# A change to a kernel

A Trainium2 kernel in raw Bass. Each change is traced through the code before it is run; then its result is given, and at the end why.

## The inputs

From the reference program:

~~~python
kernel_name = 'mk_xattn_seq_d1_seqx_r8_237627'
_drawn_inputs = setup_inputs
def setup_inputs(seed: int=0):
    np.random.seed(seed)
    _w = jnp.asarray
    def _rec_inputs():
        import jax
        import jax.numpy as jnp
        _rk = jax.random.key(seed)
        x = -0.0002928 + 1 * jax.random.normal(jax.random.fold_in(_rk, 1), (64, 64, 256), jnp.float32)
        _lenS = 64 - jax.random.randint(jax.random.fold_in(_rk, 7), (64,), 0, max(1, 64 // 4) + 1, jnp.int32)
        _lenS2 = 64 - jax.random.randint(jax.random.fold_in(_rk, 8), (64,), 0, max(1, 64 // 4) + 1, jnp.int32)
        _ctx_2048P = jax.random.normal(jax.random.fold_in(_rk, 11), (64, 16, 256), jnp.float32)
        _ctx_2048c = jax.random.dirichlet(jax.random.fold_in(_rk, 511), 0.3 * jnp.ones((16,), jnp.float32), (64, 64))
        _ctx_2048t = jnp.einsum('bsk,bkd->bsd', _ctx_2048c, _ctx_2048P)
        _ctx_2048t = _ctx_2048t * jax.lax.rsqrt(jnp.mean(jnp.square(_ctx_2048t)) + 1e-12) * 0.953939
        ctx_2048 = -1.39393e-06 + 0.999914 * (_ctx_2048t + 0.3 * jax.random.normal(jax.random.fold_in(_rk, 611), (64, 64, 256), jnp.float32))
        return (x, ctx_2048)
    x, ctx_2048 = _rec_inputs()
    def _L0_xattn_setup():
        import jax, jax.numpy as jnp
        import numpy as np
        N, C, S, S2, H, CTX = (4, 64, 256, 256, 8, 64)
        EPS = 1e-05
        key = jax.random.key(seed)
        ks = jax.random.split(key, 6)
        sd = lambda fan: 1.0 / np.sqrt(fan)
        return {'input': jax.random.normal(ks[0], (N, C, S), jnp.float32), 'context': jax.random.normal(ks[1], (N, CTX, S2), jnp.float32), 'gamma': jnp.ones((C,), jnp.float32), 'beta': jnp.zeros((C,), jnp.float32), 'Wq': jax.random.normal(ks[2], (C * H, C), jnp.float32) * sd(C), 'bq': jnp.zeros((C * H,), jnp.float32), 'Wkv': jax.random.normal(ks[3], (C * H * 2, CTX), jnp.float32) * sd(CTX), 'bkv': jnp.zeros((C * H * 2,), jnp.float32), 'Wo': jax.random.normal(ks[4], (C, C * H), jnp.float32) * sd(C * H), 'bo': jnp.zeros((C,), jnp.float32)}
    _L0_xattn_all = _L0_xattn_setup()
    _L0_xattn_in = {k: v for k, v in _L0_xattn_all.items() if k in ('gamma', 'beta', 'Wq', 'bq', 'Wkv', 'bkv', 'Wo', 'bo')}
    del _L0_xattn_all
    return {'x': x, 'ctx_2048': ctx_2048, 'L0_xattn_gamma': _L0_xattn_in['gamma'], 'L0_xattn_beta': _L0_xattn_in['beta'], 'L0_xattn_Wq': _L0_xattn_in['Wq'], 'L0_xattn_bq': _L0_xattn_in['bq'], 'L0_xattn_Wkv': _L0_xattn_in['Wkv'], 'L0_xattn_bkv': _L0_xattn_in['bkv'], 'L0_xattn_Wo': _L0_xattn_in['Wo'], 'L0_xattn_bo': _L0_xattn_in['bo']}
def setup_inputs(seed=0):
    import zlib
    import numpy as np
    out = dict(_drawn_inputs(seed))
    spreads = {'L0_xattn_gamma': (1.0, 0.2),
     'L0_xattn_beta': (0.0, 0.1),
     'L0_xattn_bq': (0.0, 0.1),
     'L0_xattn_bkv': (0.0, 0.1),
     'L0_xattn_bo': (0.0, 0.1)}
    factors = {}
    for name, (base, spread) in spreads.items():
        noise = np.random.default_rng([zlib.crc32(name.encode()), seed]).standard_normal(out[name].shape)
        drawn = base * np.exp(spread * noise) if base else spread * noise
        out[name] = jnp.asarray(drawn.astype(out[name].dtype))
    for name, factor in factors.items():
        out[name] = (out[name] * factor).astype(out[name].dtype)
    return out
~~~

## The kernel

This version passes the check below. Parts that the changes do not touch are left out, as marked.

~~~python
from contextlib import ExitStack
import concourse.bass as bass
from concourse import mybir
F32 = mybir.dt.float32
F32R = mybir.dt.float32r
ALU = mybir.AluOpType
ACT = mybir.ActivationFunctionType
AX = mybir.AxisListType
B, C, S = 64, 64, 256
K, CK = 256, 64
H = 8
EPS = 1e-5
SCALE = float(C) ** -0.5
PS = 2
NPAIR = B // PS
UNITS = PS * H
# ... lines 17 to 55 stand in the diff
    def shift(self, n):
        return Pair(self.j, self.c + n)
    def exists(self):
        return not isinstance(self.j, int) or 0 <= self.c < NPAIR
    def first(self):
        return isinstance(self.j, int) and self.c == 0
    def parity(self):
        return self.c % 2
    def count(self, per_pair, k):
        return self.j * (2 * per_pair) + (per_pair * self.c + k)
    def dma_count(self, k):
        return self.j * 16 + 16 * (self.c // 2 + k)
    def rows(self):
        return self.j * (2 * PS) + PS * self.c
def of_step(pair, item):
    return (pair.shift(item // UNITS), item % UNITS)
def work(pair, order):
    for at, kind, item in in_order(order):
        owner = pair.shift(-int(at // UNITS))
        if owner.exists():
            yield kind, item, owner
def wait(eng, sem, value):
    if not isinstance(value, int) or value > 0:
        eng.wait_ge(sem, value)
def on_both_halves(vector):
    return vector.unsqueeze(0).broadcast_to([2, C])
# ... lines 82 to 84 left out
    with eng.Fori(0, (NPAIR - 2) // 2) as j:
        steps(Pair(j, 1))
        steps(Pair(j, 2))
    steps(Pair(0, NPAIR - 1))
    steps(Pair(0, NPAIR))
def build(nc, x, ctx, gamma, beta, Wq, bq, Wkv, bkv, Wo, bo, out):
    stack = ExitStack()
    with stack:
        def sb(name, shape, dt=F32):
            return stack.enter_context(nc.sbuf_tensor(name, shape, dt))
        def pb(name, shape):
            return stack.enter_context(nc.psum_tensor(name, shape, F32))
        def sem(name):
            return stack.enter_context(nc.semaphore(name))
        wq2 = sb("wq2", [128, HP, 2, C])
        wk = sb("wk", [128, HP, CK])
        wv2 = sb("wv2", [128, HP, 2, CK])
        wo = sb("wo", [C, H * C])
        bq_col = sb("bq_col", [128, HP])
        bv_col = sb("bv_col", [128, HP])
        bo2 = sb("bo2", [128, 1])
        gamma2 = sb("gamma2", [128, 1])
        beta_col = sb("beta_col", [C, 1])
# ... lines 108 to 121 stand in the diff
        minus_half = sb("minus_half", [128, PS])
        x2 = [sb(f"x2_{i}", [128, PS, S]) for i in range(2)]
        c2 = [sb(f"c2_{i}", [128, PS, K]) for i in range(2)]
        x_res = [sb(f"x_res_{i}", [128, S]) for i in range(2)]
        moments = sb("moments", [128, PS, 6])
        mean_var = sb("mean_var", [128, PS, 2])
        mean = sb("mean", [128, PS])
        centred = sb("centred", [128, PS])
        squared = sb("squared", [128, PS])
        spread = sb("spread", [128, PS])
# ... lines 132 to 151 stand in the diff
        qk_loaded = sem("qk_loaded")
        weights_loaded = sem("weights_loaded")
        x_loaded = [sem(f"x_loaded_{i}") for i in range(2)]
        c_loaded = [sem(f"c_loaded_{i}") for i in range(2)]
        x_res_loaded = [sem(f"x_res_loaded_{i}") for i in range(2)]
        y_free = [sem(f"y_free_{i}") for i in range(2)]
        consts_ready = sem("consts_ready")
        w_mm = sem("w_mm")
        w_act = sem("w_act")
        w_dve = sem("w_dve")
        moments_ready = sem("moments_ready")
        mean_var_ready = sem("mean_var_ready")
        mean_summed = sem("mean_summed")
        centred_ready = sem("centred_ready")
        squared_ready = sem("squared_ready")
        spread_ready = sem("spread_ready")
        var_summed = sem("var_summed")
# ... lines 169 to 182 stand in the diff
        recip_ready = sem("recip_ready")
        probs_ready = sem("probs_ready")
        probs_turned = sem("probs_turned")
        probs_t_act = sem("probs_t_act")
        probs_t_dve = sem("probs_t_dve")
        values_summed = sem("values_summed")
        values_ready = sem("values_ready")
        attended = sem("attended")
        y_ready = sem("y_ready")
        ACT_EVACS = [u for u in range(UNITS) if u not in DVE_EVACS]
        def probs_t_wait(eng, pair, unit):
            if unit in DVE_EVACS:
                order = sorted(DVE_EVACS)
                wait(eng, probs_t_dve, pair.count(len(order), order.index(unit) + 1))
            else:
                wait(eng, probs_t_act, pair.count(len(ACT_EVACS), ACT_EVACS.index(unit) + 1))
        qk_weights = [(gamma2[:, :], on_both_halves(gamma))] + [
            (wq2[:, :, i, :], Wq.rearrange("(p r) c -> r p c", r=128)) for i in range(2)]
        out_weights = [(wo[:, :], Wo), (bv_col[:, :], bkv[H * C:2 * H * C].rearrange("(p r) -> r p", r=128)),
                       (bo2[:, :], on_both_halves(bo))]
        k_weights = [(wk[:, :, :], Wkv[0:H * C, :].rearrange("(p r) c -> r p c", r=128))]
        v_weights = [(beta_col[:, :], beta.unsqueeze(1)), (bq_col[:, :], bq.rearrange("(p r) -> r p", r=128))] + [
            (wv2[:, :, i, :], Wkv[H * C:2 * H * C, :].rearrange("(p r) c -> r p c", r=128)) for i in range(2)]
        QK_DMAS = len(qk_weights) + len(k_weights)
        OTHER_DMAS = len(out_weights) + len(v_weights)
        def load_weights(eng, weights, loaded):
            for dst, src in weights:
                eng.dma_start(dst, src, allow_slow_non_contiguous=True).then_inc(loaded, 16)
        block = stack.enter_context(nc.Block())
        @block.sync
        def _(sync):
            def load_x(pair, row):
                p = pair.parity()
                src = x[bass.ds(row, PS), :, :].rearrange("s c q -> c s q")
                for half in range(2):
                    sync.dma_start(x2[p][64 * half:64 * half + 64, :, :], src).then_inc(x_loaded[p], 16)
            def load_c(pair, row):
                p = pair.parity()
                src = ctx[bass.ds(row, PS), :, :].rearrange("s c q -> c s q")
                for half in range(2):
                    sync.dma_start(c2[p][64 * half:64 * half + 64, :, :], src).then_inc(c_loaded[p], 16)
            load_x(Pair(0, 0), 0)
            for p in range(2):
                sync.sem_inc(y_free[p], 16)
            load_weights(sync, k_weights, qk_loaded)
            load_c(Pair(0, 0), 0)
            load_weights(sync, v_weights, weights_loaded)
            load_x(Pair(0, 1), 2)
            load_c(Pair(0, 1), 2)
# ... lines 232 to 266 stand in the diff
                steps(Pair(j, 1))
                steps(Pair(j, 2))
            for c in range(NPAIR - 3, NPAIR + 1):
                steps(Pair(0, c))
            for p in range(2):
                sync.wait_ge(y_free[p], 16 * (NPAIR // 2 + 1))
        @block.tensor
        def _(pe):
            def query_key_products():
# ... lines 276 to 282 stand in the diff
                for p in range(HP):
                    mm = pe.transpose(turned[0][:, C * p:C * p + C], wo[:, 128 * p:128 * p + 128], ident[0:64, 0:64])
                mm.then_inc(w_mm, 1)
                pe.wait_ge(w_act, 3)
                for p in range(HP):
                    pe.matmul(turned[1][:, p:p + 1], qk[0:64, 2 * p:2 * p + 2, :], beta_col[:, :], start=True, stop=True)
                for p in range(HP):
                    for r in (0, 64):
# ... lines 291 to 300 stand in the diff
                                   wv2[r:r + 64, h // 2, :, :], wo_t2[r:r + 64, h // 2, 0, :], start=True, stop=True)
                mm.then_inc(w_mm, 1)
                for p in range(HP):
# ... lines 304 to 345 stand in the diff
                if owner.exists():
                    probs_t_wait(pe, owner, v)
                for kt in range(KT):
                    for qt in range(QT):
# ... lines 350 to 383 stand in the diff
                wait(pe, spread_ready, pair.count(1, 1))
                pe.matmul(misc[:, PS:2 * PS], ones[:, :], spread[:, :], start=True, stop=True
                          ).then_inc(var_summed, 1)
            def steps(pair):
                for kind, item, owner in work(pair, PE_ORDER):
                    if kind == "proj" and owner.first():
                        if item == 0:
# ... lines 391 to 404 stand in the diff
                        sum_spreads(owner)
            pe.wait_ge(consts_ready, 4)
            walk(pe, steps)
        @block.scalar
        def _(act):
            def query_key_steps():
                act.wait_ge(qk_loaded, 16 * QK_DMAS)
# ... lines 412 to 426 stand in the diff
                    act.copy(u_t[:, i::2, :], turned[i][:, 0:HP * C].rearrange("r (p c) -> r p c", p=HP)
                             ).then_inc(w_act, 1)
            def copy_turned(pair, unit):
# ... lines 430 to 466 stand in the diff
                        copy_turned(owner, item)
                    else:
                        copy_values(owner, item)
            load_weights(act, qk_weights, qk_loaded)
            load_weights(act, out_weights, weights_loaded)
            walk(act, steps)
        @block.vector
        def _(dve):
            def query_key_steps():
# ... lines 476 to 523 stand in the diff
                for s in range(PS):
                    dve.bn_stats(moments[:, s, :], x2[p][:, s, :]).then_inc(moments_ready, 1)
            def channel_mean_var(pair):
                for s in range(PS):
                    dve.bn_aggr(mean_var[:, s, :], moments[:, s, :]).then_inc(mean_var_ready, 1)
            def channel_spread(pair):
                wait(dve, mean_summed, pair.count(1, 1))
                dve.tensor_copy(mean[:, :], misc[:, 0:PS]).then_inc(centred_ready, 1)
                dve.tensor_tensor(centred[:, :], mean_var[:, :, 0], misc[:, 0:PS], ALU.subtract
                                  ).then_inc(centred_ready, 1)
                wait(dve, centred_ready, pair.count(2, 2))
                dve.tensor_tensor(squared[:, :], centred[:, :], centred[:, :], ALU.mult).then_inc(squared_ready, 1)
                wait(dve, squared_ready, pair.count(1, 1))
                dve.tensor_tensor(spread[:, :], squared[:, :], mean_var[:, :, 1], ALU.add).then_inc(spread_ready, 1)
            def sample_variance(pair):
                wait(dve, var_summed, pair.count(1, 1))
                dve.tensor_scalar(variance[:, :], misc[:, PS:2 * PS], EPS, None, ALU.add).then_inc(variance_ready, 1)
# ... lines 541 to 573 stand in the diff
                        row_max(owner, item)
                    elif kind == "recip":
                        reciprocal(owner, item)
                    elif kind == "moments":
                        channel_moments(owner)
                        wait(dve, moments_ready, owner.count(2, 2))
                    elif kind == "mean_var":
                        channel_mean_var(owner)
                    elif kind == "spread":
                        channel_spread(owner)
                    elif kind == "sample_var":
# ... lines 585 to 592 stand in the diff
        @block.gpsimd
        def _(pool):
            pool.memset(ident[:, :], 0.0).then_inc(consts_ready, 1)
            pool.memset(ones[:, :], 1.0 / 128).then_inc(consts_ready, 1)
            pool.memset(minus_half[:, :], -0.5).then_inc(consts_ready, 1)
            pool.wait_ge(consts_ready, 3)
            pool.affine_select(out=ident[:, :], in_=ident[:, :], compare_op=ALU.not_equal, fill=1.0, base=0,
                               pattern=[[-1, 128]], channel_multiplier=1).then_inc(consts_ready, 1)
            def divide(pair, unit):
                wait(pool, recip_ready, pair.count(UNITS, unit + 1))
                p = probs[:, unit % PROBS, :, :]
                pool.tensor_tensor(p, p, recip[:, unit, :].unsqueeze(2).broadcast_to([128, QT, K]), ALU.mult
                                   ).then_inc(probs_ready, 1)
# ... lines 606 to 641 stand in the diff
    import numpy as np
    import concourse.bacc as bacc
    from concourse.bass_utils import run_bass_kernel_spmd
    nc = bacc.Bacc("TRN2", target_bir_lowering=False, num_devices=1)
    arrays, args = {}, []
    for name in _INS:
        a = np.ascontiguousarray(inputs[name])
        arrays[f"in_{name}"] = a
        args.append(nc.dram_tensor(f"in_{name}", a.shape, mybir.dt.from_np(a.dtype), kind="ExternalInput").ap())
    args.append(nc.dram_tensor("out", (B, C, S), F32, kind="ExternalOutput").ap())
    build(nc, *args)
    r = run_bass_kernel_spmd(nc, [arrays], core_ids=[0])
    return r.results[0]["out"]
~~~

## The check

Each version is built for the chip and then run in the instruction-level simulator with its race detector on. The run must end, and the outputs must be finite and agree with the reference within bounds. A version can fail by a data race, a semaphore race, a deadlock, NaN or inf, wrong values, a read of memory that it has not written, or a refusal by the build. The simulator fills memory that was never written with NaN and refuses most reads of bytes that still belong to an earlier tile.

## Change 1, to the kernel above

~~~diff
--- before.py
+++ after.py
@@ -17,39 +17,41 @@
 QT = S // 128
 KT = K // 128
 HP = H // 2
-FILL_BANKS = 4
+FILL_PAIRS = 2
 PT_BANKS = 2
 PROBS = 8
 PROBS_T = 8
 DVE_EVACS = frozenset(range(0, UNITS, 2))
 def every(kind, at, count, distance=1.0):
     return [(at + distance * i, kind, i) for i in range(count)]
-PROJ, VALUES, DISTANCE = -8.57, -4.16, 1.87
-PE_ORDER = (every("scores", -3.69, UNITS) + every("proj", PROJ, HP, 4) + every("turn", 1.26, UNITS)
-            + every("attend", 4.1, H, PS) + every("values", VALUES, PS * KT, DISTANCE)
+STEPS = UNITS // 2
+SCORES, PROJ, VALUES = -4.4, -9.2, -6.3
+PE_ORDER = (every("scores", SCORES, STEPS, 2) + every("proj", PROJ, HP // 2, 4) + every("turn", 1.26, UNITS)
+            + every("attend", 6.1, HP, 4) + every("values", VALUES, KT, 4)
             + [(-13.42, "mean", 0), (-11.99, "var", 0)])
-ACT_ORDER = (every("t_hi", PROJ + 0.21, HP, 4) + every("exp", -2.39, UNITS)
+ACT_ORDER = (every("t_even", PROJ + 0.4, HP // 2, 4) + every("exp", -2.39, UNITS)
              + [work for work in every("copy", 1.27, UNITS) if work[2] not in DVE_EVACS]
-             + every("values", VALUES + 0.38, PS * KT, DISTANCE))
-DVE_ORDER = (every("t_lo", PROJ + 1.08, HP, 4) + every("max", -3.24, UNITS) + every("recip", -1.98, UNITS)
+             + every("values", VALUES + 0.5, KT, 4))
+DVE_ORDER = (every("t_odd", PROJ + 0.6, HP // 2, 4) + every("max", -3.24, UNITS) + every("recip", -1.98, UNITS)
              + [work for work in every("copy", 0.93, UNITS) if work[2] in DVE_EVACS]
              + [(-15.75, "moments", 0), (-14.01, "mean_var", 0), (-13.2, "spread", 0),
-                (-12.47, "sample_var", 0), (-11.46, "norm", 0), (-7.73, "c_hi", 0), (18.63, "result", 0)])
-POOL_ORDER = every("divide", -1.67, UNITS) + [(-12.79, "root", 0), (-11.54, "x_lo", 0), (-7.21, "c_lo", 0)]
-SYNC_ORDER = (every("t_hi", PROJ + 0.21 + 0.5, HP, 4) + every("t_lo", PROJ + 1.08 + 1.0, HP, 4)
-              + [(-11.46 + 1.0, "load_x", 0), (-7.21 + 2.0, "load_c", 0), (8.5, "residual", 0),
-                 (18.63 + 1.0, "store", 0)])
+                (-12.47, "sample_var", 0), (-11.46, "norm", 0), (20.63, "result", 0)])
+POOL_ORDER = every("divide", -1.67, UNITS) + [(-12.79, "root", 0)]
+SYNC_ORDER = [(-11.46 + 1.0, "load_x", 0), (SCORES + 2 * STEPS - 0.5, "load_c", 0), (10.5, "residual", 0),
+              (20.63 + 1.0, "store", 0)]
 def in_order(order):
     return sorted(order, key=lambda work: work[0] % UNITS)
 _kinds = [_kind for _, _kind, _ in in_order(DVE_ORDER)]
 assert _kinds[(_kinds.index("moments") + 1) % len(_kinds)] != "mean_var"
-FILLS = [(_kind, _item, _at) for _at, _kind, _item in in_order(PE_ORDER) if _kind in ("scores", "proj")]
+FILLS = [(_kind, _item, _at) for _at, _kind, _item in in_order(PE_ORDER) if _kind in ("scores", "proj", "values")]
 NFILL = len(FILLS)
-assert NFILL % FILL_BANKS == 0
+assert NFILL % FILL_PAIRS == 0
 def fill_of(kind, item):
     return [f[:2] for f in FILLS].index((kind, item))
-def bank_of(kind, item):
-    return fill_of(kind, item) % FILL_BANKS
+def banks_of(kind, item):
+    return fill_of(kind, item) % FILL_PAIRS
+def unit_of(head, sample):
+    return 4 * (head // 2) + 2 * sample + head % 2
 class Pair:
     def __init__(self, j, c):
         self.j, self.c = j, c
@@ -108,14 +110,10 @@
         gamma_scaled = sb("gamma_scaled", [128, 1])
         qk = sb("qk", [128, H, CK])
         qk_gamma = sb("qk_gamma", [128, H, CK])
-        w_straight = sb("w_straight", [128, H, CK], F32R)
-        w_crossed = sb("w_crossed", [128, H, CK], F32R)
         d_part = sb("d_part", [128, HP])
         d_col = sb("d_col", [128, HP])
         wo_t2 = sb("wo_t2", [128, HP, 2, C])
         u_t = sb("u_t", [128, H, C])
-        u_straight = sb("u_straight", [128, H, C], F32R)
-        u_crossed = sb("u_crossed", [128, H, C], F32R)
         out_bias = sb("out_bias", [128, 1])
         ident = sb("ident", [128, 128])
         ones = sb("ones", [128, 128])
@@ -132,20 +130,15 @@
         variance = sb("variance", [128, PS])
         rstd = sb("rstd", [128, PS])
         xhat = [sb(f"xhat_{i}", [128, PS, S]) for i in range(2)]
-        x_stack = [sb(f"x_stack_{i}", [128, PS, S], F32R) for i in range(2)]
-        c_straight = [sb(f"c_straight_{i}", [128, PS, K], F32R) for i in range(2)]
-        c_crossed = [sb(f"c_crossed_{i}", [128, PS, K], F32R) for i in range(2)]
         values = [sb(f"values_{i}", [128, PS, KT, H, C]) for i in range(2)]
-        t_up = sb("t_up", [128, HP, PS, S], F32R)
-        t_low = sb("t_low", [128, HP, PS, S], F32R)
-        t_stack = sb("t_stack", [128, H, PS, S], F32R)
+        t = sb("t", [128, HP, PS, S])
         neg_max = sb("neg_max", [128, UNITS, QT])
         denom = sb("denom", [128, UNITS, QT])
         recip = sb("recip", [128, UNITS, QT])
         probs = sb("probs", [128, PROBS, QT, K])
         probs_t = sb("probs_t", [128, PROBS_T, KT, S])
         y = [sb(f"y_{i}", [128, S]) for i in range(2)]
-        fill = [pb(f"fill_{i}", [128, 512]) for i in range(FILL_BANKS)]
+        fill = [pb(f"fill_{i}", [128, 2, 512]) for i in range(FILL_PAIRS)]
         turned = [pb(f"turned_{i}", [128, 512]) for i in range(PT_BANKS)]
         out_bank = pb("out_bank", [128, 512])
         misc = pb("misc", [128, 512])
@@ -169,14 +162,9 @@
         variance_ready = sem("variance_ready")
         rstd_ready = sem("rstd_ready")
         xhat_ready = sem("xhat_ready")
-        x_hi_ready = sem("x_hi_ready")
-        x_stack_ready = sem("x_stack_ready")
-        c_hi_ready = sem("c_hi_ready")
-        c_lo_ready = sem("c_lo_ready")
         projected = sem("projected")
-        t_hi_ready = sem("t_hi_ready")
-        t_lo_ready = sem("t_lo_ready")
-        t_stacked = [sem(f"t_stacked_{i}") for i in range(HP)]
+        t_even_ready = sem("t_even_ready")
+        t_odd_ready = sem("t_odd_ready")
         scored = sem("scored")
         max_ready = sem("max_ready")
         exp_ready = sem("exp_ready")
@@ -232,35 +220,24 @@
             def steps(pair):
                 rows = {}
                 for kind, item, owner in work(pair, SYNC_ORDER):
-                    if kind not in ("t_hi", "t_lo"):
-                        row = (owner.shift(2) if kind.startswith("load") else owner).rows()
-                        rows[kind] = row if isinstance(row, int) else sync.snap(row)
+                    row = (owner.shift(2) if kind.startswith("load") else owner).rows()
+                    rows[kind] = row if isinstance(row, int) else sync.snap(row)
                 for kind, item, owner in work(pair, SYNC_ORDER):
                     p = owner.parity()
                     if kind == "load_x" and owner.shift(2).exists():
                         wait(sync, xhat_ready, owner.count(2, 2))
                         load_x(owner.shift(2), rows[kind])
                     elif kind == "load_c" and owner.shift(2).exists():
-                        wait(sync, c_lo_ready, owner.count(2, 2))
+                        wait(sync, scored, owner.count(STEPS, STEPS))
                         load_c(owner.shift(2), rows[kind])
                     elif kind == "residual":
-                        wait(sync, attended, owner.count(H, 1 - H))
+                        wait(sync, attended, owner.count(HP, 1 - HP))
                         sync.dma_start(x_res[p][:, :], x[bass.ds(rows[kind], PS), :, :].rearrange("s c q -> (s c) q")
                                        ).then_inc(x_res_loaded[p], 16)
                     elif kind == "store":
                         wait(sync, y_ready, owner.count(1, 1))
                         sync.dma_start(out[bass.ds(rows[kind], PS), :, :].rearrange("s c q -> (s c) q"),
                                        y[p][:, :]).then_inc(y_free[p], 16)
-                    elif kind == "t_hi":
-                        wait(sync, t_hi_ready, owner.count(HP, item + 1))
-                        for o in range(2):
-                            sync.dma_start(t_stack[0:64, 2 * item + o, :, :].bitcast(F32),
-                                           t_up[64 * o:64 * o + 64, item, :, :].bitcast(F32)).then_inc(t_stacked[item], 16)
-                    elif kind == "t_lo":
-                        wait(sync, t_lo_ready, owner.count(HP, item + 1))
-                        for o in range(2):
-                            sync.dma_start(t_stack[64:128, 2 * item + o, :, :].bitcast(F32),
-                                           t_low[64 * o:64 * o + 64, item, :, :].bitcast(F32)).then_inc(t_stacked[item], 16)
             for c in (-1, 0):
                 steps(Pair(0, c))
             with sync.Fori(0, (NPAIR - 4) // 2) as j:
@@ -276,7 +253,7 @@
                 pe.wait_ge(qk_loaded, 16 * QK_DMAS)
                 for h in range(H):
                     r = 64 * (h % 2)
-                    mm = pe.matmul(fill[h % 2][:, CK * (h // 2):CK * (h // 2) + CK],
+                    mm = pe.matmul(fill[0][:, h % 2, CK * (h // 2):CK * (h // 2) + CK],
                                    wq2[r:r + 64, h // 2, :, :], wk[r:r + 64, h // 2, :], start=True, stop=True)
                 mm.then_inc(w_mm, 1)
                 pe.wait_ge(weights_loaded, 16 * OTHER_DMAS)
@@ -291,10 +268,10 @@
                         mm = pe.matmul(turned[1][r:r + 64, HP + p:HP + p + 1], wk[r:r + 64, p, :],
                                        bq_col[r:r + 64, p:p + 1], start=True, stop=True)
                 mm.then_inc(w_mm, 1)
-                pe.wait_ge(w_dve, 4)
+                pe.wait_ge(w_dve, 1)
             def output_value_products():
-                pe.wait_ge(w_act, 6)
-                pe.wait_ge(w_dve, 6)
+                pe.wait_ge(w_act, 5)
+                pe.wait_ge(w_dve, 3)
                 for h in range(H):
                     r = 64 * (h % 2)
                     mm = pe.matmul(turned[h % 2][:, C * (h // 2):C * (h // 2) + C],
@@ -304,42 +281,60 @@
                     mm = pe.matmul(out_bank[:, 0:1], wo_t2[:, p, :, :], bv_col[:, p:p + 1],
                                    start=(p == 0), stop=(p == HP - 1))
                 mm.then_inc(w_mm, 1)
-            def free_bank(pair, k):
-                k -= FILL_BANKS
+            def free_banks(pair, k):
+                k -= FILL_PAIRS
                 if k < 0:
                     pair, k = pair.shift(-1), k + NFILL
                 kind, item, step = FILLS[k]
                 owner = pair.shift(-int(step // UNITS))
                 if owner.exists():
                     if kind == "scores":
-                        wait(pe, exp_ready, owner.count(UNITS, item + 1))
+                        wait(pe, exp_ready, owner.count(UNITS, 2 * item + 2))
+                    elif kind == "proj":
+                        wait(pe, t_even_ready, owner.count(HP // 2, item + 1))
+                        wait(pe, t_odd_ready, owner.count(HP // 2, item + 1))
                     else:
-                        wait(pe, t_lo_ready, owner.count(HP, item + 1))
-            def scores(pair, v, bank):
-                h, s, p = v // PS, v % PS, pair.parity()
+                        wait(pe, values_ready, owner.count(KT, item + 1))
+            def scores(pair, step, banks):
+                hp, s, p = step // PS, step % PS, pair.parity()
                 for qt in range(QT):
-                    lhs = t_stack[:, h, s, 128 * qt:128 * qt + 128]
-                    dst = bank[:, K * qt:K * qt + K]
-                    pe.matmul(dst, lhs, c_straight[p][:, s, :], start=True, stop=False)
-                    mm = pe.matmul(dst, lhs, c_crossed[p][:, s, :], start=False, stop=True)
+                    for o in range(2):
+                        r = 64 * o
+                        mm = pe.matmul(banks[:, o, K * qt:K * qt + K], t[r:r + 64, hp, s, 128 * qt:128 * qt + 128],
+                                       c2[p][r:r + 64, s, :], start=True, stop=True)
                 mm.then_inc(scored, 1)
-            def project(pair, hp, bank):
-                xs = x_stack[pair.parity()][:, :, :]
-                pe.matmul(bank[:, :], w_straight[:, 2 * hp:2 * hp + 2, :], xs, start=True, stop=False)
-                pe.matmul(bank[:, :], w_crossed[:, 2 * hp:2 * hp + 2, :], xs, start=False, stop=True).then_inc(projected, 1)
-            def fill_bank(pair, kind, item, owner):
+            def project(pair, i, banks):
+                for o in range(2):
+                    r = 64 * o
+                    hp = 2 * i + o
+                    mm = pe.matmul(banks[:, o, :], qk_gamma[r:r + 64, 2 * hp:2 * hp + 2, :],
+                                   xhat[pair.parity()][r:r + 64, :, :], start=True, stop=True)
+                mm.then_inc(projected, 1)
+            def make_values(pair, kt, banks):
+                for s in range(PS):
+                    r = 64 * s
+                    mm = pe.matmul(banks[:, s, :], c2[pair.parity()][r:r + 64, s, 128 * kt:128 * kt + 128],
+                                   u_t[r:r + 64, :, :], start=True, stop=True)
+                mm.then_inc(values_summed, 1)
+            def fill_banks(pair, kind, item, owner):
                 k = fill_of(kind, item)
-                free_bank(pair, k)
+                free_banks(pair, k)
+                banks = fill[k % FILL_PAIRS]
                 if kind == "scores":
+                    if item % (2 * PS) == 0:
+                        wait(pe, t_even_ready, owner.count(HP // 2, item // (2 * PS) + 1))
+                        wait(pe, t_odd_ready, owner.count(HP // 2, item // (2 * PS) + 1))
+                    scores(owner, item, banks)
+                elif kind == "proj":
                     if item == 0:
-                        wait(pe, c_lo_ready, owner.count(2, 2))
-                    if item % (2 * PS) == 0:
-                        wait(pe, t_stacked[item // (2 * PS)], owner.count(64, 64))
-                    scores(owner, item, fill[k % FILL_BANKS])
+                        wait(pe, xhat_ready, owner.count(2, 2))
+                    project(owner, item, banks)
                 else:
                     if item == 0:
-                        wait(pe, x_stack_ready, owner.count(1, 1))
-                    project(owner, item, fill[k % FILL_BANKS])
+                        wait(pe, c_loaded[owner.parity()], owner.dma_count(1) * 2)
+                        if owner.first():
+                            pe.wait_ge(w_act, 7)
+                    make_values(owner, item, banks)
             def turn_probs(pair, unit):
                 wait(pe, probs_ready, pair.count(UNITS, unit + 1))
                 owner, v = of_step(pair, unit - PT_BANKS)
@@ -350,34 +345,22 @@
                         mm = pe.transpose(turned[unit % PT_BANKS][:, S * kt + 128 * qt:S * kt + 128 * qt + 128],
                                           probs[:, unit % PROBS, qt, 128 * kt:128 * kt + 128], ident[:, :])
                 mm.then_inc(probs_turned, 1)
-            def attend(pair, h):
-                units = [PS * h + s for s in range(PS)]
-                for unit in units:
+            def attend(pair, hp):
+                for unit in range(4 * hp, 4 * hp + 4):
                     probs_t_wait(pe, pair, unit)
-                if h == 0:
-                    wait(pe, values_ready, pair.count(PS * KT, PS * KT))
+                if hp == 0:
+                    wait(pe, values_ready, pair.count(KT, KT))
                     wait(pe, y_ready, pair.count(1, 0))
-                for kt in range(KT):
-                    for s in range(PS):
-                        mm = pe.matmul(out_bank[64 * s:64 * s + 64, 0:S], values[pair.parity()][:, s, kt, h, :],
-                                       probs_t[:, units[s] % PROBS_T, kt, :],
-                                       start=(h == 0 and kt == 0), stop=(h == H - 1 and kt == KT - 1))
+                for h in (2 * hp, 2 * hp + 1):
+                    for kt in range(KT):
+                        for s in range(PS):
+                            mm = pe.matmul(out_bank[64 * s:64 * s + 64, 0:S], values[pair.parity()][:, s, kt, h, :],
+                                           probs_t[:, unit_of(h, s) % PROBS_T, kt, :],
+                                           start=(h == 0 and kt == 0), stop=(h == H - 1 and kt == KT - 1))
                 mm.then_inc(attended, 1)
-            def make_values(pair, i):
-                s, kt = i // KT, i % KT
-                if i == 0:
-                    wait(pe, c_lo_ready, pair.count(2, 2))
-                    wait(pe, variance_ready, pair.count(1, 1))
-                    if pair.first():
-                        pe.wait_ge(w_dve, W_DVE)
-                else:
-                    wait(pe, values_ready, pair.count(PS * KT, i))
-                lhs = c_straight[pair.parity()][:, s, 128 * kt:128 * kt + 128]
-                pe.matmul(misc[:, :], lhs, u_straight[:, :, :], start=True, stop=False)
-                pe.matmul(misc[:, :], lhs, u_crossed[:, :, :], start=False, stop=True).then_inc(values_summed, 1)
             def sum_means(pair):
                 wait(pe, mean_var_ready, pair.count(2, 2))
-                wait(pe, values_ready, pair.count(PS * KT, 0))
+                wait(pe, variance_ready, pair.count(1, 0))
                 pe.matmul(misc[:, 0:PS], ones[:, :], mean_var[:, :, 0], start=True, stop=True
                           ).then_inc(mean_summed, 1)
             def sum_spreads(pair):
@@ -391,14 +374,12 @@
                             query_key_products()
                         elif item == 1:
                             output_value_products()
-                    if kind in ("scores", "proj"):
-                        fill_bank(pair, kind, item, owner)
+                    if kind in ("scores", "proj", "values"):
+                        fill_banks(pair, kind, item, owner)
                     elif kind == "turn":
                         turn_probs(owner, item)
                     elif kind == "attend":
                         attend(owner, item)
-                    elif kind == "values":
-                        make_values(owner, item)
                     elif kind == "mean":
                         sum_means(owner)
                     else:
@@ -412,15 +393,13 @@
                 act.mul(gamma_scaled[:, :], gamma2[:, :], SCALE).then_inc(w_act, 1)
                 act.wait_ge(w_mm, 1)
                 for i in range(2):
-                    act.copy(qk[:, i::2, :], fill[i][:, 0:HP * CK].rearrange("r (p c) -> r p c", p=HP)
+                    act.copy(qk[:, i::2, :], fill[0][:, i, 0:HP * CK].rearrange("r (p c) -> r p c", p=HP)
                              ).then_inc(w_act, 1)
-                act.wait_ge(w_dve, 1)
-                act.copy(w_crossed[:, :, :], qk_gamma[:, :, :]).then_inc(w_act, 1)
                 act.wait_ge(w_mm, 2)
                 for i in range(2):
                     act.copy(wo_t2[:, :, i, :], turned[0][:, 0:HP * C].rearrange("r (p c) -> r p c", p=HP)
                              ).then_inc(w_act, 1)
-                act.wait_ge(w_dve, 6)
+                act.wait_ge(w_dve, 3)
             def output_value_steps():
                 act.wait_ge(w_mm, 4)
                 for i in range(2):
@@ -430,37 +409,38 @@
                 wait(act, probs_turned, pair.count(UNITS, unit + 1))
                 owner, older = of_step(pair, unit - PROBS_T)
                 if owner.exists():
-                    wait(act, attended, owner.count(H, older // PS + 1))
+                    wait(act, attended, owner.count(HP, older // (2 * PS) + 1))
                 act.copy(probs_t[:, unit % PROBS_T, :, :], turned[unit % PT_BANKS][:, :]
                          ).then_inc(probs_t_act, 1)
             def exponentials(pair, unit):
-                bank = fill[bank_of("scores", unit)]
+                bank = fill[banks_of("scores", unit // 2)][:, unit % 2, :]
                 wait(act, max_ready, pair.count(UNITS, unit + 1))
                 wait(act, probs_turned, pair.count(UNITS, unit + 1 - PROBS))
                 for qt in range(QT):
                     ins = act.activation(probs[:, unit % PROBS, qt, :], bank[:, K * qt:K * qt + K], ACT.Exp,
                                          bias=neg_max[:, unit, qt:qt + 1], accum_out=denom[:, unit, qt:qt + 1])
                 ins.then_inc(exp_ready, 1)
-            def t_hi(pair, hp):
-                wait(act, projected, pair.count(HP, hp + 1))
+            def t_even(pair, i):
+                wait(act, projected, pair.count(HP // 2, i + 1))
                 if pair.shift(-1).exists():
-                    wait(act, scored, pair.shift(-1).count(UNITS, 2 * PS * (hp + 1)))
-                act.activation(t_up[:, hp, :, :], fill[bank_of("proj", hp)][:, :], ACT.Identity,
-                               bias=d_col[:, hp:hp + 1]).then_inc(t_hi_ready, 1)
-            def copy_values(pair, i):
-                wait(act, values_summed, pair.count(PS * KT, i + 1))
-                if i == 0:
-                    wait(act, attended, pair.count(H, -H))
-                act.copy(values[pair.parity()][:, i // KT, i % KT, :, :], misc[:, :]).then_inc(values_ready, 1)
+                    wait(act, scored, pair.shift(-1).count(STEPS, 2 * PS * (i + 1)))
+                act.activation(t[:, 2 * i, :, :], fill[banks_of("proj", i)][:, 0, :], ACT.Identity,
+                               bias=d_col[:, 2 * i:2 * i + 1]).then_inc(t_even_ready, 1)
+            def copy_values(pair, kt):
+                wait(act, values_summed, pair.count(KT, kt + 1))
+                if kt == 0:
+                    wait(act, attended, pair.count(HP, -HP))
+                act.copy(values[pair.parity()][:, :, kt, :, :], fill[banks_of("values", kt)][:, :, :]
+                         ).then_inc(values_ready, 1)
             def steps(pair):
                 for kind, item, owner in work(pair, ACT_ORDER):
-                    if kind == "t_hi" and owner.first():
+                    if kind == "t_even" and owner.first():
                         if item == 0:
                             query_key_steps()
                         elif item == 1:
                             output_value_steps()
-                    if kind == "t_hi":
-                        t_hi(owner, item)
+                    if kind == "t_even":
+                        t_even(owner, item)
                     elif kind == "exp":
                         exponentials(owner, item)
                     elif kind == "copy":
@@ -476,48 +456,36 @@
                 dve.wait_ge(w_act, 3)
                 dve.tensor_scalar(qk_gamma[:, :, :], qk[:, :, :], gamma_scaled[:, 0:1], None, ALU.mult
                                   ).then_inc(w_dve, 1)
-                dve.wait_ge(w_dve, 1)
-                dve.tensor_copy(w_straight[:, :, :], qk_gamma[:, :, :]).then_inc(w_dve, 1)
-                dve.wait_ge(w_dve, 2)
-                dve.wait_ge(w_act, 4)
-                for w, r in ((w_straight, 64), (w_crossed, 0)):
-                    dve.tensor_tensor(w[r:r + 64, :, :], qk_gamma[r:r + 64, :, :], w[r:r + 64, :, :].bitcast(F32),
-                                      ALU.subtract).then_inc(w_dve, 1)
                 dve.wait_ge(w_mm, 3)
                 dve.tensor_scalar(d_part[:, :], turned[1][:, 0:HP], SCALE, None, ALU.mult).then_inc(w_dve, 1)
-                dve.wait_ge(w_dve, 5)
+                dve.wait_ge(w_dve, 2)
                 dve.scalar_tensor_tensor(out=d_col[:, :], in0=turned[1][:, HP:2 * HP], scalar=SCALE, in1=d_part[:, :],
                                          op0=ALU.mult, op1=ALU.add).then_inc(w_dve, 1)
+                dve.wait_ge(w_dve, 3)
             def output_value_steps():
-                dve.wait_ge(w_act, 8)
-                dve.tensor_copy(u_straight[:, :, :], u_t[:, :, :]).then_inc(w_dve, 1)
-                dve.tensor_copy(u_crossed[:, :, :], u_t[:, :, :]).then_inc(w_dve, 1)
-                dve.wait_ge(w_dve, 8)
-                for u, r in ((u_straight, 64), (u_crossed, 0)):
-                    dve.tensor_tensor(u[r:r + 64, :, :], u_t[r:r + 64, :, :], u[r:r + 64, :, :].bitcast(F32),
-                                      ALU.subtract).then_inc(w_dve, 1)
                 dve.wait_ge(w_mm, 5)
                 dve.tensor_tensor(out_bias[:, :], out_bank[:, 0:1], bo2[:, :], ALU.add).then_inc(w_dve, 1)
             def copy_turned(pair, unit):
                 wait(dve, probs_turned, pair.count(UNITS, unit + 1))
                 owner, older = of_step(pair, unit - PROBS_T)
                 if owner.exists():
-                    wait(dve, attended, owner.count(H, older // PS + 1))
+                    wait(dve, attended, owner.count(HP, older // (2 * PS) + 1))
                 dve.tensor_copy(probs_t[:, unit % PROBS_T, :, :], turned[unit % PT_BANKS][:, :]
                                 ).then_inc(probs_t_dve, 1)
             def row_max(pair, unit):
-                wait(dve, scored, pair.count(UNITS, unit + 1))
+                wait(dve, scored, pair.count(STEPS, unit // 2 + 1))
                 dve.tensor_reduce(neg_max[:, unit, :],
-                                  fill[bank_of("scores", unit)][:, :].rearrange("p (t k) -> p t k", t=QT),
+                                  fill[banks_of("scores", unit // 2)][:, unit % 2, :].rearrange("p (t k) -> p t k", t=QT),
                                   AX.X, ALU.max, negate=True).then_inc(max_ready, 1)
             def reciprocal(pair, unit):
                 wait(dve, exp_ready, pair.count(UNITS, unit + 1))
                 dve.reciprocal(recip[:, unit, :], denom[:, unit, :]).then_inc(recip_ready, 1)
-            def t_lo(pair, hp):
-                wait(dve, t_hi_ready, pair.count(HP, hp + 1))
-                dve.scalar_tensor_tensor(out=t_low[:, hp, :, :], in0=fill[bank_of("proj", hp)][:, :], scalar=d_col[:, hp:hp + 1],
-                                         in1=t_up[:, hp, :, :].bitcast(F32), op0=ALU.add, op1=ALU.subtract
-                                         ).then_inc(t_lo_ready, 1)
+            def t_odd(pair, i):
+                wait(dve, projected, pair.count(HP // 2, i + 1))
+                if pair.shift(-1).exists():
+                    wait(dve, scored, pair.shift(-1).count(STEPS, 2 * PS * (i + 1)))
+                dve.tensor_scalar(t[:, 2 * i + 1, :, :], fill[banks_of("proj", i)][:, 1, :], d_col[:, 2 * i + 1:2 * i + 2],
+                                  None, ALU.add).then_inc(t_odd_ready, 1)
             def channel_moments(pair):
                 p = pair.parity()
                 wait(dve, x_loaded[p], pair.dma_count(1) * 2)
@@ -541,33 +509,28 @@
             def normalise(pair):
                 wait(dve, rstd_ready, pair.count(1, 1))
                 if not isinstance(pair.j, int) or pair.c > 1:
-                    wait(dve, projected, pair.count(HP, -HP))
+                    wait(dve, projected, pair.count(HP // 2, -(HP // 2)))
                 for s in range(PS):
                     dve.tensor_scalar(xhat[pair.parity()][:, s, :], x2[pair.parity()][:, s, :], mean[:, s:s + 1], rstd[:, s:s + 1],
                                       ALU.subtract, ALU.mult).then_inc(xhat_ready, 1)
-                wait(dve, xhat_ready, pair.count(2, 2))
-                dve.tensor_copy(x_stack[pair.parity()][:, :, :], xhat[pair.parity()][:, :, :]).then_inc(x_hi_ready, 1)
-            def context_hi(pair):
-                p = pair.parity()
-                wait(dve, c_loaded[p], pair.dma_count(1) * 2)
-                dve.tensor_copy(c_straight[p][0:64, :, :], c2[p][0:64, :, :]).then_inc(c_hi_ready, 1)
-                dve.tensor_copy(c_crossed[p][64:128, :, :], c2[p][64:128, :, :]).then_inc(c_hi_ready, 1)
             def result(pair):
                 p = pair.parity()
-                wait(dve, attended, pair.count(H, H))
+                wait(dve, attended, pair.count(HP, HP))
+                if pair.first():
+                    dve.wait_ge(w_dve, 4)
                 wait(dve, x_res_loaded[p], pair.dma_count(1))
                 wait(dve, y_free[p], pair.dma_count(1))
                 dve.scalar_tensor_tensor(out=y[p][:, :], in0=out_bank[:, 0:S], scalar=out_bias[:, 0:1], in1=x_res[p][:, :],
                                          op0=ALU.add, op1=ALU.add).then_inc(y_ready, 1)
             def steps(pair):
                 for kind, item, owner in work(pair, DVE_ORDER):
-                    if kind == "t_lo" and owner.first():
+                    if kind == "t_odd" and owner.first():
                         if item == 0:
                             query_key_steps()
                         elif item == 1:
                             output_value_steps()
-                    if kind == "t_lo":
-                        t_lo(owner, item)
+                    if kind == "t_odd":
+                        t_odd(owner, item)
                     elif kind == "copy":
                         copy_turned(owner, item)
                     elif kind == "max":
@@ -585,8 +548,6 @@
                         sample_variance(owner)
                     elif kind == "norm":
                         normalise(owner)
-                    elif kind == "c_hi":
-                        context_hi(owner)
                     else:
                         result(owner)
             walk(dve, steps)
@@ -606,36 +567,13 @@
             def inverse_root(pair):
                 wait(pool, variance_ready, pair.count(1, 1))
                 pool.tensor_tensor(rstd[:, :], variance[:, :], minus_half[:, :], ALU.pow).then_inc(rstd_ready, 1)
-            def x_lo(pair):
-                wait(pool, x_hi_ready, pair.count(1, 1))
-                half = x_stack[pair.parity()][64:128, :, :]
-                pool.tensor_tensor(half, xhat[pair.parity()][64:128, :, :], half.bitcast(F32), ALU.subtract).then_inc(x_stack_ready, 1)
-            def context_lo(pair):
-                p = pair.parity()
-                wait(pool, c_hi_ready, pair.count(2, 2))
-                pool.tensor_tensor(c_straight[p][64:128, :, :], c2[p][64:128, :, :],
-                                   c_crossed[p][64:128, :, :].bitcast(F32), ALU.subtract).then_inc(c_lo_ready, 1)
-                wait(pool, c_lo_ready, pair.count(2, 1))
-                pool.tensor_tensor(c_crossed[p][0:64, :, :], c2[p][0:64, :, :],
-                                   c_straight[p][0:64, :, :].bitcast(F32), ALU.subtract).then_inc(c_lo_ready, 1)
             def steps(pair):
-                done = None
                 for kind, item, owner in work(pair, POOL_ORDER):
-                    if kind in ("x_lo", "c_lo") and done:
-                        wait(pool, probs_ready, done[0].count(UNITS, done[1] + 1))
                     if kind == "divide":
                         divide(owner, item)
-                        done = owner, item
-                    elif kind == "root":
+                    else:
                         inverse_root(owner)
-                    elif kind == "x_lo":
-                        x_lo(owner)
-                        wait(pool, x_stack_ready, owner.count(1, 1))
-                    else:
-                        context_lo(owner)
-                        wait(pool, c_lo_ready, owner.count(2, 2))
             walk(pool, steps)
-W_DVE = 11
 _INS = ["x", "ctx_2048", "L0_xattn_gamma", "L0_xattn_beta", "L0_xattn_Wq", "L0_xattn_bq", "L0_xattn_Wkv",
         "L0_xattn_bkv", "L0_xattn_Wo", "L0_xattn_bo"]
 def kernel(**inputs):
~~~

### Trace

1. The hunks in order, without judgement.
   - Constants: `FILL_BANKS = 4` becomes `FILL_PAIRS = 2`. PE, ACT, DVE and sync orders are re-timed, and Pool's loses `x_lo` and `c_lo`. `values` joins `FILLS`. `unit_of` is new.
   - SBUF: the F32R stacks and `t_up`/`t_low`/`t_stack` go, and `t` [128, HP, PS, S] comes in.
   - PSUM: `fill` is two tensors of [128, 2, 512].
   - Semaphores: `t_even_ready` and `t_odd_ready` replace the hi/lo and stacked ones.
   - Sync: `load_c` waits on `scored`; the t DMAs go.
   - PE: set-up waits are renumbered (`w_dve` 1, `w_act` 5, `w_dve` 3). `free_banks`, `scores`, `project`, `make_values`, `attend` and `sum_means` are rewritten.
   - ACT and DVE: set-up is shortened, `t_even`/`t_odd` appear, `copy_values` reads `fill`, and `result` gains a wait for `w_dve` 4.
   - Pool: `x_lo` and `context_lo` go. `W_DVE` goes.

2. PSUM space. The banks are 2*2 for `fill`, 2 for `turned`, 1 for `out_bank` and 1 for `misc`, so 8 of 8. SBUF only shrinks, since `t` replaces three larger tensors. Both fit.

3. Unit numbering. `scores` step = PS*hp + s writes bank o for head 2*hp + o. The readers use `unit // 2` and `unit % 2`, so unit = 2*step + o = 4*hp + 2*s + o. `unit_of(h, s)` gives 4*(h//2) + 2*s + h%2, the same number. Head 5, sample 1: 8 + 2 + 1 = 11, step 5, bank 1. Consistent.

4. Row tiles and banks. The two row tiles (partitions 0-63 and 64-127) may run together, and the Trainium skill's PSUM page forbids two row tiles in one bank at once. In `scores` and `project` row half o writes `banks[:, o, ...]`; in `make_values` half s writes `banks[:, s, :]`. In `query_key_products` half h%2 writes `fill[0][:, h % 2, ...]`. In these writes each half has its own bank.

5. Operand contents. `project` uses `qk_gamma[r:r + 64, 2 * hp:2 * hp + 2, :]`; both partition halves of `wq2` are copies by the two `i` columns of the left operand, so the halves of `qk` match. `x2` and `c2` are loaded once per half. Output rows 0-63 carry head 2*hp and rows 64-127 head 2*hp + 1, which is what `t[r:r + 64, hp, s, ...]` reads. Shapes agree.

6. Set-up semaphore counts.
   - `w_act`: gamma_scaled 1, qk 2 and 3, `wo_t2` 4 and 5, `u_t` 6 and 7.
   - `w_dve`: `qk_gamma` 1, `d_part` 2, `d_col` 3, `out_bias` 4.
   - `w_mm`: 1 after qk, 2 after the `wo` transposes, 3 after the bias columns, then 4 and 5 in `output_value_products`.
   The renumbered waits match these counts: 3 covers `d_col` and 5 covers `wo_t2`. Does `make_values` wait for the right value? `pe.wait_ge(w_act, 7)` is the second `u_t` copy, so the number is right. Whether it can be reached depends on the order of PE's stream.

7. PE order for the first pair. `every("proj", PROJ, HP // 2, 4)` with HP = 4 gives proj 0 at -9.2 and proj 1 at -5.2. `every("values", VALUES, KT, 4)` with KT = 2 gives values 0 at -6.3 and values 1 at -2.3. Sorted modulo 16: proj 0 at 6.8, values 0 at 9.7, proj 1 at 10.8, scores 0 at 11.6, scores 1 at 13.6, values 1 at 13.7. All of these have `at // UNITS` = -1, so in the call for c = -1 the owner is pair 0. The start of `walk` lies in left-out lines, but any call that produces pair 0's early work yields these three in that order.

8. PE up to values 0. Proj 0 has `owner.first()`, so `query_key_products` runs. It ends with `pe.wait_ge(w_dve, 1)`, which DVE supplies after `w_act` 3. ACT supplies `w_act` 2 and 3 after `w_mm` 1. Then `project` 0 waits for `xhat_ready` 2, which comes from x2, the means and the Pool root, all before 6.8 in the order. This far the stream moves.

9. PE at values 0. `free_banks` takes k: the sorted fills are scores 3, 4, 5 (1.6, 3.6, 5.6), proj 0 (k = 3), scores 6, 7 (7.6, 9.6), values 0 (k = 6), proj 1 (k = 7). For k = 6 it looks at k = 4, scores 6, whose owner is pair -1 and does not exist, so nothing is waited. Then item is 0, `c_loaded[0]` is met by the initial `load_c`, and `owner.first()` issues `pe.wait_ge(w_act, 7)`.

10. Who raises `w_act` to 7? Only `act.copy(u_t[:, i::2, :], turned[i]...)` in ACT's `output_value_steps`, after `act.wait_ge(w_mm, 4)`. ACT reaches it at `t_even` item 1. `w_mm` reaches 4 only through `mm.then_inc(w_mm, 1)` in PE's `output_value_products`, since the earlier three increments belong to `query_key_products`. PE calls that function under `elif item == 1` of `kind == "proj"`, at 10.8, behind values 0 at 9.7 in the same stream.

11. Could another path break the cycle? PE's instruction stream is in program order, and the wait blocks all that follows; the Trainium skill allows only a weight load to move ahead of matmuls in flight, and no matmul is pulled past a wait. ACT itself finishes `query_key_steps` (`w_act` = 5, `w_dve` 3 arrives) and `t_even` 0, then sits at `w_mm` 4 with `w_mm` = 3. `w_act` stays at 5, short of 7. DVE stands at `w_mm` 5 in `t_odd` item 1. Nothing else increments `w_mm`. The cycle is closed on every schedule.

12. Contrast with the earlier version: proj 1 stood at -4.57 and values at -4.16, so `output_value_products` came first. The new `VALUES = -6.3` with `PROJ = -9.2` reverses that.

13. Other places, briefly. `load_c` overwrites `c2` after `scored` count STEPS; both values items precede scores 7 in PE order and matmuls complete in program order, so these reads are covered. `t_even`/`t_odd` wait on the previous pair's scores 2*PS*(i+1) = 4 or 8, covering hp 2i and 2i+1. `copy_values` moves 2*512 values per partition from PSUM into [2, 8, 64] slots, equal in count. `sum_means` waits for the previous `variance_ready`, the last reader of `misc`. No race is met before the stop.

14. Weighing. Before the stop, every visible read has its writer and wait. The certain fault is PE waiting at values 0 for `u_t` copies that depend on products queued after it on PE. The forecast is a deadlock during pair 0's set-up.

Verdict before the run: it deadlocks (chance of passing: 2 in 100).

### Result

The version deadlocked.

~~~text
DeadlockException: Deadlock detected!
simulate(): machine quiescent with 48 timeline(s) still parked — deadlock:
  core 0 I-1219: parked on SemWait { wait: SyncWait { sync_type: semaphore, id: 135, ant_name: Some("values_summed"), wait_mode: sem_ge_imm, wait_value: Some(1), wait_reg: None }, receive_overhead_ns: 8 }
  core 0 I-1758: parked on SemWait { wait: SyncWait { sync_type: semaphore, id: 111, ant_name: Some("w_mm"), wait_mode: sem_ge_imm, wait_value: Some(5), wait_reg: None }, receive_overhead_ns: 7 }
[cut]
~~~

## Trying a fix

Step 10 found PE's cycle. DVE is likely parked at `w_mm` 5; `values_summed` 1 is ACT's `copy_values` 0, at 10.2 before `t_even` 1. The message is cut. Values must follow proj 1; scores must follow the turns whose copies stand ahead of the exponentials freeing their banks, since s6 needs exp 11 behind copy 7.

~~~diff
--- before.py
+++ after.py
@@ -26,5 +26,5 @@
     return [(at + distance * i, kind, i) for i in range(count)]
 STEPS = UNITS // 2
-SCORES, PROJ, VALUES = -4.4, -9.2, -6.3
+SCORES, PROJ, VALUES = -3.3, -9.2, -3.35
 PE_ORDER = (every("scores", SCORES, STEPS, 2) + every("proj", PROJ, HP // 2, 4) + every("turn", 1.26, UNITS)
             + every("attend", 6.1, HP, 4) + every("values", VALUES, KT, 4)
~~~

Proj 1 (10.8) now precedes values 0 (12.65), and ACT's `t_even` 1 (11.2) precedes `copy_values` 0 (13.15). Scores 6 moves to 8.7, behind turn 7 and exp 11; values 0 follows exp 15 (12.61) yet precedes scores 0 (12.7), keeping the `c_loaded` wait first. NFILL stays 12 and no space changes. The margins are narrow, and a race that the deadlock hid remains the main risk. Chance of passing: 83 in 100.

The patched version failed with a data race.

~~~text
PsumBankConflict: PSUM bank conflict (core 0): PE WRITE(fill_1) and the earlier DVE READ(fill_1) both use PSUM bank 3, partitions 0-31, and nothing orders them: the earlier instruction is DVE instruction #15 and engine PE is only synchronized with DVE instructions through #14. Two engines may not access one 2048-byte PSUM bank within the same 32-partition quadrant at the same time, reads included and whether or not their bytes overlap (here partitions 0-127 on DVE and 0-127 on PE): the bank is one single-ported RAM per partition and the hardware does not arbitrate. On trn2 the NEFF runs to completion and NRT reports TRAINIUM_NC_ERROR_TYPE_PSUM_COLLISION (NRT_EXEC_COMPLETED_WITH_ERR, code 1004), a colliding read can return corrupted data and a colliding Activation or DVE write is mostly dropped; measured for every pairing of a PE write, an Activation read or write and a DVE read or write in one block, clean across quadrants and across banks. Order the two with a semaphore wait, or put them on different banks. (neuron-cc's scheduler fences such pairs, in a pass concourse does not run; 
~~~

### A second try, on top of the first

The deadlock is gone; the new order opened a bank race. DVE instruction #15 is likely `t_odd` 0: two moments, two mean_vars, four in spread, one variance, two normalisations and three in `query_key_steps` make 14. `t_odd` 0 reads the odd half of `fill_1`. With fills sorted as v1, s2, s3, s4, s5, p0, s6, s7, p1, v0, s0, s1, values 0 is k = 9, also `fill_1`. `free_banks` looks only at k = 7, scores 7 of pair -1, which does not exist, and so waits for nothing; proj 0 at k = 5 was the last real user. `w_dve` 3 covers #14 only, while `w_act` 7 covers `t_even` 0. Values 0 of the first pair must wait for `t_odd_ready` 1. At the tail, scores 7 likewise skips proj 0 of pair 64, but scores 6's wait for exp 11 covers exp 9.

~~~diff
--- before.py
+++ after.py
@@ -335,4 +335,5 @@
                         if owner.first():
                             pe.wait_ge(w_act, 7)
+                            pe.wait_ge(t_odd_ready, 1)
                     make_values(owner, item, banks)
             def turn_probs(pair, unit):
~~~

`t_odd` 0 increments `t_odd_ready` when its read of `fill_1` is done, so the write by values 0 follows it. Proj 0 and DVE's set-up need nothing after values 0, so the wait closes no cycle. The later increment by `t_odd` 1 comes after the counted one on DVE, which keeps the count sound. A race further along, unreached so far, is the remaining risk. Chance of passing: 85 in 100.

The patched version passed the check.

The check passes; not run on a chip. `t_odd_ready` 1 cures the race. No run tested moving `SCORES` alone. "Values must follow proj 1" is false: the set-up calls on PE and ACT could both move ahead of values 0 instead. "The new order opened a bank race" is false: in change 1's order proj 1, k = 7, already skipped scores 7 after proj 0. `free_banks` could look further back instead. The second try's "pair 64" is false: `NPAIR` is 32, so the missing pair at the tail is pair 32.

## Why change 1 failed

Each engine's stream runs in order, so a wait must not need an increment queued behind it; this comes from the code. A chip would hang as well (not run): the Trainium skill's hang page lists unsatisfiable semaphore waits as a cause.

The second rule is that a bank's new writer must be ordered after the last reader that exists on each other engine within the same 32-partition quadrant. `free_banks` looks back one use, and drops the wait when that use belongs to a pair that does not exist, such as pair -1, although an older use may still be read. Before the change, scores 0 waited on `t_stacked[0]`, which followed `t_lo` 0, before scores 2 reused proj 0's bank.

The trace in hindsight. Steps 7, 9 and 10 decided it, and the real cause of the deadlock was reached.

Step 11 is false on ACT: "then sits at `w_mm` 4 with `w_mm` = 3". ACT values 0 is at -5.8, or 10.2, and t_even 1 at -4.8, or 11.2, so ACT stops earlier, at `values_summed` 1. ACT thus closes a loop with PE before it reaches `w_mm` 4, and `w_act` does stay at 5; either loop alone would deadlock.

Step 9 notes that a fill of pair -1 leaves "nothing is waited", but does not ask whether an older fill of that bank is still being read. In change 1's order that gap lay at proj 1 on `fill_1`, while values 0 was on `fill_0`; the first try's order put values 0 on `fill_1`, where the race was reported and the last patch adds the missing wait.

Two smaller slips did not affect the forecast. Step 2 says that `t` replaces three larger tensors, but `t_up` and `t_low` have the shape of `t` and only `t_stack` is larger; SBUF use does still shrink. Step 5 calls the partition halves of `wq2` copies, but they hold the even and the odd heads; the copies are its two `i` columns, and these make the halves of `qk` match.

Step 7 left part of `walk` unseen; the result settles that pair 0's set-up is reached.

To carry over. When a change re-times per-engine work lists, sort each list modulo the period and check that one-time set-up attached to one kind of work still precedes, on every engine, the first work that waits for its result, directly or through another engine; where a wait is skipped because the earlier owner does not exist, check what last used the buffer.
